# A change to a kernel

A Trainium2 kernel in raw Bass. Each change is traced through the code before it is run; then its result is given, and at the end why.

## The inputs

From the reference program:

~~~python
kernel_name = 'mk_early_fusion_d1_tok_img1024_r4_4a8fe6'
~~~

The reference program's inputs, by name, type and shape:

~~~text
x: float32 [16, 3, 96, 96]
txt: float32 [16, 32, 256]
L0_tok_W: float32 [768, 256]
L0_tok_b: float32 [256]
L0_tok_cls_token: float32 [1, 1, 256]
L0_tok_pos_embedding: float32 [1, 37, 256]
L0_tok_gamma: float32 [256]
L0_tok_beta: float32 [256]
L0_attn_Wq: float32 [256, 256]
L0_attn_bq: float32 [256]
L0_attn_Wk: float32 [256, 256]
L0_attn_bk: float32 [256]
L0_attn_Wv: float32 [256, 256]
L0_attn_bv: float32 [256]
L0_attn_Wg: float32 [256, 256]
L0_attn_bg: float32 [256]
L0_attn_Wo: float32 [256, 256]
L0_attn_bo: float32 [256]
L0_attn_gamma: float32 [256]
L0_attn_beta: float32 [256]
L0_ffn_w1s: float32 [256, 1024]
L0_ffn_w2s: float32 [256, 1024]
L0_ffn_w3s: float32 [1024, 256]
L0_ffn_W1: float32 [8, 256, 1024]
L0_ffn_W2: float32 [8, 256, 1024]
L0_ffn_W3: float32 [8, 1024, 256]
L0_ffn_Wg: float32 [256, 8]
~~~

## The kernel

This version passes the check below. Parts that the changes do not touch are left out, as marked.

~~~python
from contextlib import ExitStack
import concourse.bass as bass
import numpy as np
from concourse import mybir
F32 = mybir.dt.float32
F32R = mybir.dt.float32r
I32 = mybir.dt.int32
ALU = mybir.AluOpType
ACT = mybir.ActivationFunctionType
AX = mybir.AxisListType
P = 128
EPS = 1e-5
DECAY = 0.99
HEADS = 16
DH = 16
PATCH = 16
GB = 4
E_ROUTED = 8
ROWS = 128
def shapes_of(B, C, HW, S_TXT, D, F):
    z = {}
    z["B"], z["C"], z["HW"], z["D"], z["F"] = B, C, HW, D, F
    z["HP"] = HW // PATCH
    z["NP"] = z["HP"] ** 2
    z["NC"] = z["NP"] + 1
    z["S"] = z["NC"] + S_TXT
    z["T"] = B * z["S"]
    z["NG"] = B // GB
# ... lines 29 to 31 left out
def constants(z):
    S = z["S"]
    n_thr = -(-z["T"] // ROWS)
    cols, parts = {}, []
    def put(name, a):
        full = np.zeros((P, a.shape[1]), np.float32)
        full[:a.shape[0]] = a
        at = sum(x.shape[1] for x in parts)
        cols[name] = (at, at + a.shape[1])
        parts.append(full)
    put("ident", np.eye(P, dtype=np.float32))
# ... lines 43 to 46 left out
    decay = np.power(np.float32(DECAY), np.maximum(diff, 0), dtype=np.float32)
    put("decay", np.where(diff >= 0, decay / np.float32(DH ** 0.5), 0).astype(np.float32))
# ... lines 49 to 55 left out
    head = np.arange(P) // DH
# ... lines 57 to 59 left out
def build(nc, a, out, z, cols):
    B, C, D, F, S, NC, NP, HP, HW, T = (z[k] for k in ("B", "C", "D", "F", "S", "NC", "NP", "HP", "HW", "T"))
    NG, SH, MAXR = z["NG"], z["SH_TILES"], z["MAX_ROUTED"]
    KD = D // P
    KX = C * PATCH * PATCH // P
    GS = GB * S
    QR = HP * B
    XH = HP // 2 * QR
    ZP = 84
    HALF = F // 2
    FC = HALF // P
    WCOLS = KD * F
    E = E_ROUTED
    NTHR = cols["thr"][1] - cols["thr"][0]
    X_ROWS = (SH + MAXR + 2) * ROWS
    xs = nc.dram_tensor("xs", (X_ROWS, D), F32, kind="Internal").ap()
    ys = nc.dram_tensor("ys", ((SH + MAXR) * ROWS, D), F32, kind="Internal").ap()
    hs = nc.dram_tensor("hs", (SH * ROWS, D), F32, kind="Internal").ap()
    row_d = nc.dram_tensor("row_d", (SH * ROWS, 1), I32, kind="Internal").ap()
    with ExitStack() as ctx:
# ... lines 80 to 84 left out
        def sb(name, shape, dt=F32, at=kept):
            size = -(-int(np.prod(shape[1:])) * 4 // 64) * 64
            assert at[0] + size <= at[1], f"no room for {name}: {at}"
            at[0] += size
            return nc.alloc_sbuf_tensor_at(name, shape, dt, offset=at[0] - size)
# ... lines 90 to 94 left out
        w_parts = sb("w_parts", [P, 2, 2, 3 * WCOLS], F32R, at=[base, base + 4 * part])
# ... lines 96 to 100 left out
        def cst(name, n=P):
            lo, hi = cols[name]
            return const[0:n, lo:hi]
        rest = list(kept)
        fronts = [spare, list(rest)]
        def front_sb(name, shape, dt=F32):
            size = -(-int(np.prod(shape[1:])) * 4 // 64) * 64
# ... lines 108 to 114 stand in the diff
        zero = front_sb("zero", [ZP, D])
        w_tok = front_sb("w_tok", [P, KX, D])
        w_q, w_k, w_v, w_g, w_o = (front_sb(n, [P, KD, D]) for n in ("w_q", "w_k", "w_v", "w_g", "w_o"))
        w_r = front_sb("w_r", [P, KD, E])
        vec_rows = front_sb("vec_rows", [6 * KD, P])
        vec = front_sb("vec", [P, 6 * KD])
        row_bias = front_sb("row_bias", [NC, D])
        gam_b = front_sb("gam_b", [NC, D])
        bet_b = front_sb("bet_b", [NC, D])
# ... lines 124 to 126 left out
        tokT_all = front_sb("tokT_all", [P, KD, B, NC])
        tokT = front_sb("tokT", [P, KD, GB, S])
        tok = front_sb("tok", [NC, GB, D])
        xn = front_sb("xn", [S, GB, D])
        xnT = front_sb("xnT", [P, KD, GS])
        qq = front_sb("qq", [P, KD, GB, 2, S])
        kT = front_sb("kT", [P, KD, GS])
        vv = front_sb("vv", [S, GB, D])
        gate = front_sb("gate", [P, KD, GS])
        pr = front_sb("pr", [S, 2, HEADS, S])
        rn = front_sb("rn", [S, GB, D])
        uT = front_sb("uT", [P, KD, GS])
        h2 = front_sb("h2", [S, GB, D])
        xn2 = front_sb("xn2", [S, GB, D])
# ... lines 141 to 147 stand in the diff
        pick = front_sb("pick", [S, B, E])
        tot = front_sb("tot", [S, E, B])
        cin = front_sb("cin", [S, E, B])
        cex = front_sb("cex", [S, E, B])
        cnt = front_sb("cnt", [S, E])
        over = front_sb("over", [S, E, NTHR])
        tiles = front_sb("tiles", [S, E])
# ... lines 155 to 163 left out
        xr = sb("xr", [ROWS, D], at=rear)
        xT_hi = sb("xT_hi", [P, KD, ROWS], F32R, at=rear)
        xT_lo = sb("xT_lo", [P, KD, ROWS], F32R, at=rear)
        gl = sb("gl", [ROWS, 2, HALF], at=rear)
        hid = sb("hid", [ROWS, 2, HALF], at=rear)
        hT_hi = sb("hT_hi", [P, 2, FC, ROWS], F32R, at=rear)
        hT_lo = sb("hT_lo", [P, 2, FC, ROWS], F32R, at=rear)
        y_sb = sb("y_sb", [ROWS, 2, D], at=rear)
        row_t = sb("row_t", [ROWS, SH], I32, at=rear)
        h_fl = sb("h_fl", [ROWS, SH, D], at=rear)
        ysh = sb("ysh", [ROWS, SH, D], at=rear)
        yg = sb("yg", [ROWS, SH, D], at=rear)
        pS = ps("pS", [P, 4, 512])
        pT = ps("pT", [P, 2, 512])
        pV = ps("pV", [P, 2, 512])
        pU = [(pS[:, 0, :], pS[:, 1, :]), (pS[:, 2, :], pS[:, 3, :])]
        pH = [pT[:, 0, :], pT[:, 1, :]]
        pY, pX = pV[:, 0, 0:D], pV[:, 1, 0:KD * ROWS]
# ... lines 182 to 188 stand in the diff
        for n in lns:
            for k in ("st", "mv", "sd", "r", "nmr"):
                s[f"{n}_{k}"] = sem(f"{n}_{k}")
        x_in = a["x"]
# ... lines 193 to 195 left out
        def _(sp):
# ... lines 197 to 205 left out
            sp.dma_start(tok[0:1, 0, :], a["cls"][0]).then_inc(s["rest_in"], 16)
            sp.dma_start(gam_b[:, :], a["tg"].partition_broadcast(NC)).then_inc(s["rest_in"], 16)
            sp.dma_start(bet_b[:, :], a["tb"].partition_broadcast(NC)).then_inc(s["rest_in"], 16)
            sp.dma_start(bv_b[:, :], a["bv"].partition_broadcast(S)).then_inc(s["rest_in"], 16)
            sp.dma_start(bo_b[:, :], a["bo"].partition_broadcast(S)).then_inc(s["rest_in"], 16)
            sp.dma_start(h[NC:S, :, :], a["txt"].rearrange("b t d -> t b d")).then_inc(s["txt_in"], 16)
            for w, v in ((w_q, "Wq"), (w_k, "Wk"), (w_v, "Wv"), (w_g, "Wg"), (w_o, "Wo"), (w_r, "Wr")):
# ... lines 213 to 240 left out
        def _(pool):
# ... lines 242 to 248 left out
            pool.dma_start(xs[T:X_ROWS, :].rearrange("(c p) d -> p c d", p=ZP),
                           zero[:, :].unsqueeze(1).to_broadcast([ZP, n, D])).then_inc(s["zero_out"], 16)
            n = MAXR - E
            pool.dma_start(ys[(SH + E) * ROWS:, :].rearrange("(p c) d -> p c d", c=2 * n),
                           zero[0:ROWS // 2, :].unsqueeze(1).to_broadcast([ROWS // 2, 2 * n, D])).then_inc(s["zero_y"], 16)
            pool.wait_ge(s["rest_in"], 112)
            pool.wait_ge(s["txt_in"], 16)
            def residual_bias(g):
                pool.wait_ge(s["ht_ok"], g + 1)
                pool.wait_ge(s["h2_st"], 16 * g)
                pool.wait_ge(s["xn2_ok"], g)
                pool.tensor_tensor(h2[:, :, :], h[:, bass.ds(g * GB, GB), :],
                                   bo_b[:, :].unsqueeze(1).to_broadcast([S, GB, D]), ALU.add).then_inc(s["hb_ok"], 1)
# ... lines 262 to 271 left out
            pool.wait_ge(s["rows_ok"], 1)
            pool.wait_ge(s["xn2_cp"], 16 * NG)
# ... lines 274 to 277 left out
            pool.dma_start(row_d[0:T, :].rearrange("(b t) o -> t (b o)", t=S), rows_sb[0:S, :],
                           allow_slow_non_contiguous=True).then_inc(s["row_st"], 16)
            pool.wait_ge(s["row_st"], 16)
# ... lines 281 to 297 left out
        def _(pe):
            ident = cst("ident")
            def mm(o, l, r, start, stop):
                return pe.matmul(o, l, r, start=start, stop=stop)
            banks = [pS[:, r, :] for r in range(4)] + [pT[:, 0, :], pT[:, 1, :], pV[:, 0, :], pV[:, 1, :]]
            def x1():
                for j in range(2 * KX):
# ... lines 305 to 312 left out
                    for q in range(HP // 2):
                        wp = j % 2 * (HP // 2) + q
                        at = wp * PATCH * PATCH + (k % 2) * P
                        last = pe.transpose(banks[j % 8][:, q * QR:(q + 1) * QR], img_p[:, k // 2, at:at + P],
                                            ident[0:QR, 0:QR])
                    last.then_inc(s["xtr"], 1)
            def x2():
                pe.wait_ge(s["pt_act"], 4)
                pe.wait_ge(s["pt_dve"], 4)
                for k in range(KX):
                    pe.wait_ge(s["pt_act"], k + 1)
                    pe.wait_ge(s["pt_dve"], k + 1)
                    for m in range(KD):
                        for hf in range(2):
                            last = mm(banks[4 + 2 * m + hf][:, 0:XH], w_tok[:, k, m * P:(m + 1) * P],
                                      pt[:, k, hf * XH:(hf + 1) * XH], k == 0, k == KX - 1)
                last.then_inc(s["tokmm"], 1)
# ... lines 330 to 428 stand in the diff
            pe.wait_ge(s["vecs_in"], 96)
            pe.transpose(pV[:, 0, 0:6 * KD], vec_rows[:, :], ident[0:6 * KD, 0:6 * KD]).then_inc(s["vec_t"], 1)
            pe.wait_ge(s["vec_ok"], 1)
            x1()
            pe.wait_ge(s["rest_in"], 112)
            x2()
            pe.wait_ge(s["emb_act"], 1)
            pe.wait_ge(s["emb_dve"], 1)
# ... lines 437 to 458 stand in the diff
            mm(pV[0:S, 1, 0:B * E], cst("ones", S)[:, 0:S], picks, True, True).then_inc(s["count_mm"], 1)
            def x_transpose(t):
                pe.wait_ge(s["xr_in"], 16 * t + 16)
                for m in range(KD):
                    last = pe.transpose(pX[:, m * ROWS:(m + 1) * ROWS], xr[:, m * P:(m + 1) * P], ident)
                last.then_inc(s["xt"], 1)
            def up(hf, par, name):
                for k in range(KD):
                    xh, xl = xT_hi[:, k, :], xT_lo[:, k, :]
                    for part, st, w in ((xh, True, w_hi), (xh, False, w_lo), (xl, False, w_hi)):
                        for j in range(2):
                            at = j * WCOLS + k * F + hf * HALF
                            last = mm(pU[hf][j], part, w[:, par, at:at + HALF],
                                      k == 0 and st, k == KD - 1 and part is xl)
                last.then_inc(s[name], 1)
            def hid_transpose(hf, name):
                for c in range(FC):
                    last = pe.transpose(pH[hf][:, c * P:(c + 1) * P], hid[:, hf, c * P:(c + 1) * P], ident)
                last.then_inc(s[name], 1)
            def down(hf, par):
                for c in range(FC):
                    at = 2 * WCOLS + (hf * FC + c) * D
                    for n, (l, w) in enumerate(((hT_hi, w_hi), (hT_hi, w_lo), (hT_lo, w_hi))):
                        last = mm(pY, l[:, hf, c, :], w[:, par, at:at + D], hf == 0 and c == 0 and n == 0,
                                  hf == 1 and c == FC - 1 and n == 2)
                return last
            def slot(t, e, par, e1, par1, first=False, final=False):
# ... lines 486 to 492 left out
                if not first:
# ... lines 494 to 504 left out
                if not first:
# ... lines 506 to 511 left out
            slot(0, 0, 0, 0, 0, first=True)
# ... lines 513 to 515 left out
            pe.wait_ge(s["tab_ok"], 1)
            nt = pe.value_load(tab[0:1, MAXR + 1:MAXR + 2], min_val=SH + E - 1, max_val=SH + MAXR - 1) + 1
            with pe.Fori(SH, nt) as t:
                e1 = pe.value_load(tab[0:1, bass.ds(t - SH, 1)], min_val=0, max_val=E)
                e = pe.value_load(tab[0:1, bass.ds(t - SH + 1, 1)], min_val=1, max_val=E)
                slot(t, e, bass.ds(e % 2, 1), e1, bass.ds(e1 % 2, 1))
# ... lines 522 to 533 stand in the diff
                                          scale=l["r"][0:n, b:b + 1])
                last.then_inc(s[done], 1)
            def regroup(c):
                act.wait_ge(s["img_in"], 16 * HP)
                act.activation(img_p[:, c, :].rearrange("q (wp r v) -> q wp r v", r=PATCH, v=PATCH),
                           img[:, c, :].rearrange("q (r wp v) -> q wp r v", r=PATCH, v=PATCH), ACT.Copy).then_inc(s["imgp_act"], 1)
            def x1():
                for j in range(0, 2 * KX, 2):
                    act.wait_ge(s["xtr"], j + 1)
                    act.activation(pt[:, j // 2, 0:XH], ([pS[:, r, :] for r in range(4)] + [pT[:, 0, :], pT[:, 1, :],
                                   pV[:, 0, :], pV[:, 1, :]])[j % 8][:, 0:XH], ACT.Copy).then_inc(s["pt_act"], 1)
                act.wait_ge(s["tokmm"], 1)
                act.wait_ge(s["vec_ok"], 1)
                for hf in range(2):
                    dst = tokT_all[:, 0, :, 1:NC].rearrange("p b (hp wp) -> p wp hp b", wp=HP)
                    last = act.activation(dst[:, hf * HP // 2:(hf + 1) * HP // 2],
                                          pT[:, hf, 0:XH].rearrange("p (wp hp b) -> p wp hp b", hp=HP, b=B),
                                          ACT.Identity, bias=vec[:, 0:1])
                last.then_inc(s["emb_act"], 1)
            def x2(g):
# ... lines 554 to 587 stand in the diff
                norm("l2", lambda b: h2[:, b, :], xn2, "xn2_ok", S, g)
                hrows = hs[0:T, :].rearrange("(b t) d -> t b d", t=S)
                act.dma_start(hrows[:, bass.ds(g * GB, GB), :], h2[:, :, :]).then_inc(s["h2_st"], 16)
# ... lines 591 to 600 stand in the diff
            act.wait_ge(s["eps_set"], 1)
            regroup(1)
            x1()
            act.wait_ge(s["emb_act"], 1)
            act.wait_ge(s["emb_dve"], 1)
# ... lines 606 to 635 stand in the diff
                act.wait_ge(s["xt"], t + 1)
                act.activation(xT_hi[:, :, :].rearrange("p k n -> p (k n)"), pX, ACT.Copy).then_inc(s["xhi"], 1)
            def slot(t, split=None, first=False, final=False, gated=False):
# ... lines 639 to 642 left out
                if not first:
                    act.wait_ge(s["tr1"], t)
                    act.wait_ge(s["y_mm"], t - 1)
                    act.activation(hT_hi[:, 1, :, :].rearrange("p c n -> p (c n)"), pH[1], ACT.Copy).then_inc(s["hi1"], 1)
# ... lines 647 to 656 left out
                if not first:
                    act.wait_ge(s["y_mm"], t)
                    y_at = bass.ds((t + 1) % 2, 1)
                    act.wait_ge(s["y_st"], 16 * (t - 1))
                    act.activation(y_sb[:, y_at, :].rearrange("p a d -> p (a d)"), pY, ACT.Copy).then_inc(s["y_ev"], 1)
                    act.wait_ge(s["y_ev"], t)
                    act.dma_start(ys[bass.ds((t - 1) * ROWS, ROWS), :],
                                  y_sb[:, y_at, :].rearrange("p a d -> p (a d)")).then_inc(s["last_st" if final else "y_st"], 16)
                if not final:
                    act.wait_ge(s["tr0"], t + 1)
                    act.activation(hT_hi[:, 0, :, :].rearrange("p c n -> p (c n)"), pH[0], ACT.Copy).then_inc(s["hi0"], 1)
                if split:
                    split(1)
            act.wait_ge(s["xn2_st"], 16 * NG)
            act.wait_ge(s["zero_out"], 16)
            act.wait_ge(s["zero_y"], 16)
            act.wait_ge(s["tab_ok"], 1)
            act.wait_ge(s["h2_st"], 16 * NG)
# ... lines 675 to 680 left out
            slot(0, split=split_first, first=True)
# ... lines 682 to 686 left out
            act.wait_ge(s["tab_ok"], 1)
            nt = act.value_load(tab[0:1, MAXR + 1:MAXR + 2], min_val=SH + E - 1, max_val=SH + MAXR - 1) + 1
            with act.Fori(SH, nt) as t:
                e1 = act.value_load(tab[0:1, bass.ds(t - SH, 1)], min_val=0, max_val=E)
                e = act.value_load(tab[0:1, bass.ds(t - SH + 1, 1)], min_val=1, max_val=E)
# ... lines 692 to 696 left out
                def split_dyn(k, m):
                    act.wait_ge(s[f"w{m}_in"], 16 * k + 16)
                    act.activation(w_hi[:, bass.ds(k % 2, 1), m * WCOLS:(m + 1) * WCOLS].rearrange("p a n -> p (a n)"),
                                   raw[m][:, :], ACT.Copy).then_inc(s["wsp_hi"], 1)
                slot(t, split=split_next)
# ... lines 702 to 714 stand in the diff
            def recip(name, n, g, with_mean=True):
                l = lns[name]
                dve.wait_ge(s[name + "_sd"], g + 1)
                dve.reciprocal(l["r"][0:n, :], l["sd"][0:n, :]).then_inc(s[name + "_r"], 1)
                if with_mean:
                    dve.wait_ge(s[name + "_r"], g + 1)
                    dve.scalar_tensor_tensor(out=l["nmr"][0:n, :], in0=l["mv"][0:n, :, 0], scalar=-1.0,
                                             in1=l["r"][0:n, :], op0=ALU.mult, op1=ALU.mult).then_inc(s[name + "_nmr"], 1)
# ... lines 723 to 726 left out
            def x1():
                for j in range(1, 2 * KX, 2):
                    dve.wait_ge(s["xtr"], j + 1)
                    bank = (pS[:, j % 8, :] if j % 8 < 4 else (pT if j % 8 < 6 else pV)[:, j % 2, :])
                    dve.tensor_copy(pt[:, j // 2, XH:2 * XH], bank[:, 0:XH]).then_inc(s["pt_dve"], 1)
                dve.wait_ge(s["tokmm"], 1)
                for hf in range(2):
                    dst = tokT_all[:, 1, :, 1:NC].rearrange("p b (hp wp) -> p wp hp b", wp=HP)
                    last = dve.tensor_scalar(dst[:, hf * HP // 2:(hf + 1) * HP // 2],
                                             pV[:, hf, 0:XH].rearrange("p (wp hp b) -> p wp hp b", hp=HP, b=B),
                                             vec[:, 1:2], None, ALU.add)
                last.then_inc(s["emb_dve"], 1)
            def x3(g):
                dve.wait_ge(s["tok_t"], g + 1)
                dve.tensor_tensor(tok[:, :, :], pT[0:NC, :, :].rearrange("t a (b d) -> t (a b) d", d=D),
                                  row_bias[:, :].unsqueeze(1).to_broadcast([NC, GB, D]), ALU.add).then_inc(s["tok_ok"], 1)
            def x4a(g):
                dve.wait_ge(s["tok_ok"], g + 1)
# ... lines 745 to 765 stand in the diff
            def x6(g):
                dve.wait_ge(s["xn_t"], 2 * g + 2)
                dve.wait_ge(s["g_mm"], 2 * g)
                dve.tensor_copy(xnT[:, 1, :], pT[:, 1, 0:GS]).then_inc(s["xnT_dve"], 1)
            def x7(g):
                dve.wait_ge(s["sc"], GB * g)
                for m in range(KD):
                    dve.wait_ge(s["q_mm"], 2 * g + m + 1)
                    for o, which in enumerate(("even", "odd")):
                        last = dve.tensor_scalar(qq[:, m, :, o, :], pS[:, 2 + m, 0:GS].rearrange("p (b t) -> p b t", b=GB),
                                                 vec[:, KD + m:KD + m + 1], cst(which), ALU.add, ALU.mult)
                last.then_inc(s["q_ok"], 1)
                dve.wait_ge(s["v_mm"], g + 1)
                dve.wait_ge(s["pv"], GB * g)
                dve.tensor_tensor(vv[:, :, :], pT[0:S, :, :].rearrange("t a (b d) -> t (a b) d", d=D),
                                  bv_b[:, :].unsqueeze(1).to_broadcast([S, GB, D]), ALU.add).then_inc(s["v_ok"], 1)
            def y1(g, b):
                dve.wait_ge(s["sc"], GB * g + b + 1)
                if b >= 2:
                    dve.wait_ge(s["pv"], GB * g + b - 1)
                dve.tensor_tensor(pr[:, b % 2, :, :].rearrange("t (r m) s -> t r m s", r=4),
# ... lines 787 to 795 stand in the diff
                dve.tensor_tensor(uT[:, :, :], uT[:, :, :], gate[:, :, :], ALU.mult).then_inc(s["u_ok"], 1)
# ... lines 797 to 814 stand in the diff
            dve.wait_ge(s["rest_in"], 112)
            dve.tensor_tensor(row_bias[0:1, :], row_bias[0:1, :], tok[0:1, 0, :], ALU.add).then_inc(s["cls_ok"], 1)
            regroup(0)
            regroup(2)
            x1()
            dve.wait_ge(s["cls_ok"], 1)
# ... lines 821 to 858 stand in the diff
                ins.then_inc(s["route"], 1)
                dve.wait_ge(s["route"], n[0])
            dve.wait_ge(s["lg_ok"], NG)
            be = [S, B, E]
            then(dve.tensor_reduce(mx[:, :], lg[:, :, :], AX.X, ALU.max))
            then(dve.tensor_tensor(eq[:, :, :], lg[:, :, :], mx[:, :].unsqueeze(2).to_broadcast(be), ALU.is_equal))
            then(dve.scalar_tensor_tensor(out=posm[:, :, :], in0=eq[:, :, :], scalar=-float(E),
                                          in1=cst("expert_late", S).unsqueeze(1).to_broadcast(be),
                                          op0=ALU.mult, op1=ALU.add))
            then(dve.tensor_reduce(idx[:, :], posm[:, :, :], AX.X, ALU.min))
            dve.tensor_tensor(pick[:, :, :], cst("expert", S).unsqueeze(1).to_broadcast(be),
                              idx[:, :].unsqueeze(2).to_broadcast(be), ALU.is_equal).then_inc(s["pick_ok"], 1)
            dve.wait_ge(s["count_mm"], 1)
            then(dve.tensor_copy(tot[:, :, :], pV[0:S, 1, 0:B * E].rearrange("t (b e) -> t e b", e=E)))
            fl = "t e b -> t (e b)"
            then(dve.tensor_tensor_scan(cin[:, :, :].rearrange(fl), cst("ones", S)[:, 0:B * E], tot[:, :, :].rearrange(fl),
                                        0.0, ALU.mult, ALU.add))
            then(dve.tensor_tensor(cex[:, :, :], cin[:, :, :], tot[:, :, :], ALU.subtract))
            then(dve.tensor_tensor(cnt[:, :], cin[:, :, B - 1], cex[:, :, 0], ALU.subtract))
            then(dve.tensor_tensor(over[:, :, :], cnt[:, :].unsqueeze(2).to_broadcast([S, E, NTHR]),
                                   cst("thr", S).unsqueeze(1).to_broadcast([S, E, NTHR]), ALU.is_gt))
            then(dve.tensor_reduce(tiles[:, :], over[:, :, :], AX.X, ALU.add))
            then(dve.tensor_tensor_scan(tin[:, :], cst("ones", S)[:, 0:E], tiles[:, :], 0.0, ALU.mult, ALU.add))
            then(dve.tensor_tensor(tex[:, :], tin[:, :], tiles[:, :], ALU.subtract))
            then(dve.scalar_tensor_tensor(out=delta[:, :], in0=tex[:, :], scalar=float(ROWS), in1=cex[:, :, 0],
                                          op0=ALU.mult, op1=ALU.subtract))
            then(dve.tensor_tensor(pos[:, :, :].rearrange("t b e -> t e b"), cex[:, :, :],
                                   delta[:, :].unsqueeze(2).to_broadcast([S, E, B]), ALU.add))
            then(dve.tensor_tensor(posm[:, :, :], pos[:, :, :], pV[0:S, 0, 0:B * E].rearrange("t (b e) -> t b e", e=E), ALU.add))
            then(dve.tensor_tensor(pos[:, :, :], posm[:, :, :], pick[:, :, :], ALU.mult))
            then(dve.tensor_reduce(row_f[:, :], pos[:, :, :], AX.X, ALU.add))
            dve.tensor_scalar(rows_sb[0:S, :], row_f[:, :], float(SH * ROWS), None, ALU.add).then_inc(s["rows_ok"], 1)
# ... lines 891 to 895 left out
            dve.tensor_copy(tab[0:1, :], tab_f[:, :]).then_inc(s["tab_ok"], 1)
# ... lines 897 to 908 left out
            def hidden(hf, t):
                dve.wait_ge(s[f"g{hf}"], t + 1)
                dve.wait_ge(s[f"tr{hf}"], t)
                dve.tensor_tensor(hid[:, hf, :], pU[hf][1], gl[:, hf, :], ALU.mult).then_inc(s[f"hid{hf}"], 1)
# ... lines 913 to 934 left out
            dve.wait_ge(s["tab_ok"], 1)
# ... lines 936 to 947 left out
            for c in range(SH):
                n_r = min(ROWS, T - c * ROWS)
                dve.tensor_tensor(ysh[0:n_r, c, :], ysh[0:n_r, c, :], h_fl[0:n_r, c, :], ALU.add).then_inc(s["sum1"], 1)
            dve.wait_ge(s["gathered"], 16 * SH)
            for c in range(SH):
                n_r = min(ROWS, T - c * ROWS)
                dve.wait_ge(s["sum1"], c + 1)
                dve.tensor_tensor(h_fl[0:n_r, c, :], ysh[0:n_r, c, :], yg[0:n_r, c, :], ALU.add).then_inc(s["sum2"], 1)
# ... lines 956 to 961 left out
def kernel(**inputs):
# ... lines 963 to 966 left out
    B, C, H, _ = arrays["x"].shape
# ... lines 968 to 974 left out
~~~

## The check

Each version is built for the chip and then run in the instruction-level simulator with its race detector on. The run must end, and the outputs must be finite and agree with the reference within bounds. A version can fail by a data race, a semaphore race, a deadlock, NaN or inf, wrong values, a read of memory that it has not written, or a refusal by the build. The simulator fills memory that was never written with NaN and refuses most reads of bytes that still belong to an earlier tile. The race detector takes semaphore waits and drains, with what follows from them, as order. Queue order serves between TensorE's matmuls and transposes, except in the row-tile case below; on another engine it does not order a compute instruction's write after an earlier compute instruction's read, whatever the distance. It also counts as data races, when nothing orders them, two engines on one PSUM bank and 32-partition quadrant, reads included; two matmuls from different row tiles of one tiling mode into one bank and quadrant; and two Pool instructions in which different Q7 cores both read or both write the same 16 partitions, the cores being counted from each operand's start partition. A wait on an engine's compute instruction covers its earlier compute instructions. Most reads of SBUF or PSUM bytes last written under another tensor's name are refused, padding included.

## Change 1, to the kernel above

~~~diff
--- before.py
+++ after.py
@@ -108,7 +108,7 @@
             at = next(x for x in fronts if x[0] + size <= x[1])
             return sb(name, shape, dt, at=at)
         eps = front_sb("eps", [P, 1])
-        tick = front_sb("tick", [1, 1])
+        tick = front_sb("tick", [1, 5])
         even = [base, base + 2 * part]
         img = sb("img", [QR, C, PATCH * HW], at=even)
         img_p = sb("img_p", [QR, C, PATCH * HW], at=even)
@@ -141,7 +141,7 @@
         x2T = front_sb("x2T", [P, KD, GS])
         lg = front_sb("lg", [S, B, E])
         lns = {n: {k: front_sb(f"{n}_{k}s", [S, GB] + w) for k, w in
-                   (("st", [6]), ("mv", [2]), ("sd", []), ("r", []), ("nmr", []))} for n in ("lt", "lx", "lr", "l2")}
+                   (("st", [6]), ("mv", [2]), ("sd", []), ("r", []), ("nmr", []), ("tick", []))} for n in ("lt", "lx", "lr", "l2")}
         mx = front_sb("mx", [S, B])
         eq = front_sb("eq", [S, B, E])
         idx = front_sb("idx", [S, B])
@@ -182,7 +182,7 @@
         names = """zero_y last_st cls_ok const_in attn_in vecs_in txt_in img_in rest_in w0_in w1_in w2_in eps_set col_set zero_set zero_out
             vec_t vec_ok xtr pt_act pt_dve tokmm tokT_ok imgp_act imgp_dve emb_act emb_dve tok_t tok_ok ht_c ht_ok xn_ok xn_t xnT_act xnT_dve
             q_mm k_mm v_mm g_mm q_ok k_ok v_ok g_ok sc p_ok pv rn_ok rn_t z_ok u_ok o_mm hb_ok h2_ok xn2_ok
-            h2_st xn2_st xn2_cp x2_t x2T_act x2T_dve lg_mm lg_ok pick_ok count_mm route rows_ok tab_ok row_st
+            h2_st xn2_st xn2_cp x2_t x2T_ok lg_mm lg_ok pick_ok count_mm route rows_ok tab_ok row_st
             scattered wsp_hi wsp_lo12 wsp_lo3 xr_in xt xhi xlo u0 u1 g0 g1 hid0 hid1 tr0 tr1 hi0 hi1 lo0 lo1
             y_mm y_ev y_st row_in h_in ysh_in gathered sum1 sum2 out_st""".split()
         s = {n: sem(n) for n in names}
@@ -330,99 +330,94 @@
             def x3(g):
                 pe.wait_ge(s["tokT_ok"], g + 1)
                 pe.wait_ge(s["v_ok"], g)
-                if not isinstance(g, int) or g > 1:
-                    pe.wait_ge(s["x2T_dve"], g - 1)
-                    pe.wait_ge(s["x2T_act"], g - 1)
                 for b in range(GB):
                     for m in range(KD):
                         at = (b % 2) * D + m * P
                         last = pe.transpose(pT[0:S, b // 2, at:at + P], tokT[:, m, b, :], ident)
                 last.then_inc(s["tok_t"], 1)
-            def transposes(src, name):
+            def transposes(bank, src, name):
                 for m in range(KD):
                     for b in range(GB):
-                        last = pe.transpose(pT[:, m, b * S:(b + 1) * S], src[:, b, m * P:(m + 1) * P], ident[0:S, 0:S])
+                        last = pe.transpose(bank[:, m, b * S:(b + 1) * S], src[:, b, m * P:(m + 1) * P], ident[0:S, 0:S])
                     last.then_inc(s[name], 1)
             def x6(g):
                 pe.wait_ge(s["xn_ok"], g + 1)
-                transposes(xn, "xn_t")
-            def project(bank, w, name):
+                if not isinstance(g, int) or g > 1:
+                    pe.wait_ge(s["lg_ok"], g - 1)
+                transposes(pT, xn, "xn_t")
+            def project(g, banks, w, name):
                 for m in range(KD):
                     for k in range(KD):
-                        last = mm(pS[:, bank + m, 0:GS], w[:, k, m * P:(m + 1) * P], xnT[:, k, :], k == 0, k == KD - 1)
+                        last = mm(banks[:, m, 0:GS], w[:, k, m * P:(m + 1) * P], xnT[:, k, :], k == 0, k == KD - 1)
                     last.then_inc(s[name], 1)
-            def x7(g):
+            def to_tokens(bank, left, w, name):
+                for b in range(GB):
+                    for k in range(KD):
+                        last = mm(bank[0:S, b // 2, (b % 2) * D:(b % 2 + 1) * D], left[:, k, b * S:(b + 1) * S],
+                                  w[:, k, :], k == 0, k == KD - 1)
+                last.then_inc(s[name], 1)
+            def x7_qkv(g):
                 pe.wait_ge(s["xnT_act"], g + 1)
                 pe.wait_ge(s["xnT_dve"], g + 1)
-                project(2, w_q, "q_mm")
-                pe.wait_ge(s["h2_ok"], g)
-                project(0, w_k, "k_mm")
-                pe.wait_ge(s["z_ok"], g)
+                pe.wait_ge(s["p_ok"], GB * g)
+                project(g, pS[:, 2:4, :], w_q, "q_mm")
+                project(g, pS[:, 0:2, :], w_k, "k_mm")
+                to_tokens(pT, xnT, w_v, "v_mm")
+            def x7_gate(g):
+                pe.wait_ge(s["q_ok"], g + 1)
+                project(g, pS[:, 2:4, :], w_g, "g_mm")
+            def scores(g, b):
+                if b == 0:
+                    pe.wait_ge(s["q_ok"], g + 1)
+                    pe.wait_ge(s["k_ok"], g + 1)
+                    pe.wait_ge(s["g_ok"], g + 1)
+                else:
+                    pe.wait_ge(s["p_ok"], GB * g + b)
+                for m in range(KD):
+                    for r in range(4):
+                        q = slice(32 * r, 32 * r + 32)
+                        last = mm(pS[0:S, r, m * 2 * S:(m + 1) * 2 * S], kT[q, m, b * S:(b + 1) * S],
+                                  qq[q, m, b, :, :], True, True)
+                last.then_inc(s["sc"], 1)
+            def retain(g, b):
+                pe.wait_ge(s["p_ok"], GB * g + b + 1)
+                if b == 0:
+                    pe.wait_ge(s["v_ok"], g + 1)
+                    pe.wait_ge(s["h2_ok"], g)
+                for hd in range(HEADS):
+                    m, r, o = hd // 8, hd % 8 // 2, hd % 2
+                    last = mm(pV[0:S, b // 2, (b % 2) * D + hd * DH:(b % 2) * D + (hd + 1) * DH],
+                              pr[:, b % 2, r * 4 + m * 2 + o, :], vv[:, b, hd * DH:(hd + 1) * DH], True, True)
+                last.then_inc(s["pv"], 1)
+            def y1(g, between):
+                for b in range(GB + 1):
+                    if b < GB:
+                        scores(g, b)
+                    if b:
+                        retain(g, b - 1)
+                    if b in between:
+                        between[b]()
+            def y3(g):
+                pe.wait_ge(s["rn_ok"], g + 1)
+                transposes(pV, rn, "rn_t")
+            def y4(g):
+                pe.wait_ge(s["u_ok"], g + 1)
+                to_tokens(pV, uT, w_o, "o_mm")
+            def y6_transpose(g, last=False):
+                pe.wait_ge(s["xn2_ok"], g + 1)
+                pe.wait_ge(s["v_ok"], min(g + 2, NG) if isinstance(g, int) else g + 2)
+                if last:
+                    pe.wait_ge(s["lg_ok"], g)
+                elif isinstance(g, int) and g == NG - 2:
+                    pass
+                else:
+                    pe.wait_ge(s["tok_ok"], g + 3)
+                transposes(pT, xn2, "x2_t")
+            def y6_logits(g):
+                pe.wait_ge(s["x2T_ok"], g + 1)
                 for b in range(GB):
                     for k in range(KD):
-                        last = mm(pT[0:S, b // 2, (b % 2) * D:(b % 2 + 1) * D], xnT[:, k, b * S:(b + 1) * S],
-                                  w_v[:, k, :], k == 0, k == KD - 1)
-                last.then_inc(s["v_mm"], 1)
-                pe.wait_ge(s["rn_ok"], g)
-                for m in range(KD):
-                    for k in range(KD):
-                        last = mm(pV[:, m, 0:GS], w_g[:, k, m * P:(m + 1) * P], xnT[:, k, :], k == 0, k == KD - 1)
-                    last.then_inc(s["g_mm"], 1)
-            def y1(g):
-                pe.wait_ge(s["q_ok"], g + 1)
-                pe.wait_ge(s["k_ok"], g + 1)
-                pe.wait_ge(s["lg_ok"], g)
-                def scores(b):
-                    if b:
-                        pe.wait_ge(s["p_ok"], GB * g + b)
-                    for m in range(KD):
-                        for r in range(4):
-                            q = slice(32 * r, 32 * r + 32)
-                            last = mm(pS[0:S, r, m * 2 * S:(m + 1) * 2 * S], kT[q, m, b * S:(b + 1) * S],
-                                      qq[q, m, b, :, :], True, True)
-                    last.then_inc(s["sc"], 1)
-                def retain(b):
-                    pe.wait_ge(s["p_ok"], GB * g + b + 1)
-                    if b == 0:
-                        pe.wait_ge(s["v_ok"], g + 1)
-                        pe.wait_ge(s["g_ok"], g + 1)
-                    for hd in range(HEADS):
-                        m, r, o = hd // 8, hd % 8 // 2, hd % 2
-                        last = mm(pV[0:S, b // 2, (b % 2) * D + hd * DH:(b % 2) * D + (hd + 1) * DH],
-                                  pr[:, b % 2, r * 4 + m * 2 + o, :], vv[:, b, hd * DH:(hd + 1) * DH], True, True)
-                    last.then_inc(s["pv"], 1)
-                scores(0)
-                for b in range(1, GB):
-                    scores(b)
-                    retain(b - 1)
-                retain(GB - 1)
-            def y3(g, last=False):
-                pe.wait_ge(s["rn_ok"], g + 1)
-                if not last:
-                    pe.wait_ge(s["xnT_act"], g + 2)
-                    pe.wait_ge(s["xnT_dve"], g + 2)
-                else:
-                    pe.wait_ge(s["x2T_act"], g)
-                    pe.wait_ge(s["x2T_dve"], g)
-                transposes(rn, "rn_t")
-            def y4(g):
-                pe.wait_ge(s["u_ok"], g + 1)
-                for b in range(GB):
-                    for k in range(KD):
-                        last = mm(pS[0:S, b // 2, (b % 2) * D:(b % 2 + 1) * D], uT[:, k, b * S:(b + 1) * S],
-                                  w_o[:, k, :], k == 0, k == KD - 1)
-                last.then_inc(s["o_mm"], 1)
-            def y6(g, last=False):
-                pe.wait_ge(s["xn2_ok"], g + 1)
-                if not last:
-                    pe.wait_ge(s["v_ok"], g + 2)
-                    pe.wait_ge(s["q_ok"], g + 2)
-                transposes(xn2, "x2_t")
-                pe.wait_ge(s["x2T_act"], g + 1)
-                pe.wait_ge(s["x2T_dve"], g + 1)
-                for b in range(GB):
-                    for k in range(KD):
-                        last = mm(pS[0:S, 3, b * E:(b + 1) * E], x2T[:, k, b * S:(b + 1) * S], w_r[:, k, :],
+                        last = mm(pT[0:S, 0, b * E:(b + 1) * E], x2T[:, k, b * S:(b + 1) * S], w_r[:, k, :],
                                   k == 0, k == KD - 1)
                 last.then_inc(s["lg_mm"], 1)
             pe.wait_ge(s["const_in"], 16)
@@ -437,22 +432,26 @@
             x3(0)
             x6(0)
             pe.wait_ge(s["attn_in"], 96)
-            x7(0)
-            def step(i):
-                x3(i + 1)
-                y1(i)
+            x7_qkv(0)
+            x7_gate(0)
+            def step(i, first=False):
+                if first:
+                    y1(i, {0: lambda: x3(i + 1)})
+                else:
+                    y1(i, {0: lambda: x3(i + 1), 1: lambda: y6_transpose(i - 1), 2: lambda: y6_logits(i - 1)})
                 x6(i + 1)
+                x7_qkv(i + 1)
                 y3(i)
+                x7_gate(i + 1)
                 y4(i)
-                x7(i + 1)
-                y6(i)
-            step(0)
+            step(0, first=True)
             with pe.Fori(1, NG - 1) as i:
                 step(i)
-            y1(NG - 1)
-            y3(NG - 1, last=True)
+            y1(NG - 1, {1: lambda: y6_transpose(NG - 2), 2: lambda: y6_logits(NG - 2)})
+            y3(NG - 1)
             y4(NG - 1)
-            y6(NG - 1, last=True)
+            y6_transpose(NG - 1, last=True)
+            y6_logits(NG - 1)
             pe.wait_ge(s["pick_ok"], 1)
             picks = pick[:, :, :].rearrange("t b e -> t (b e)")
             mm(pV[0:S, 0, 0:B * E], cst("earlier", S), picks, True, True)
@@ -522,12 +521,12 @@
             slot(nt, E, 0, E, 0, final=True)
         @block.scalar
         def _(act):
-            def norm(name, src, dst, done, n, g):
+            def deviation(name, n, g):
                 l = lns[name]
                 act.wait_ge(s[name + "_mv"], g + 1)
                 act.activation(l["sd"][0:n, :], l["mv"][0:n, :, 1], ACT.Sqrt, bias=eps[0:n, :]).then_inc(s[name + "_sd"], 1)
-                if dst is None:
-                    return
+            def norm(name, src, dst, done, n, g):
+                l = lns[name]
                 act.wait_ge(s[name + "_nmr"], g + 1)
                 for b in range(GB):
                     last = act.activation(dst[:, b, :], src(b), ACT.Identity, bias=l["nmr"][0:n, b:b + 1],
@@ -554,34 +553,39 @@
                 act.wait_ge(s["tok_t"], g)
                 act.activation(tokT[:, :, :, 0:NC], tokT_all[:, :, bass.ds(g * GB, GB), :], ACT.Copy).then_inc(s["tokT_ok"], 1)
             def x5(g):
+                deviation("lx", S, g)
                 act.wait_ge(s["xn_t"], 2 * g)
                 norm("lx", lambda b: h[:, bass.ds(g * GB + b, 1), :].rearrange("t b d -> t (b d)"), xn, "xn_ok", S, g)
             def x6(g):
                 act.wait_ge(s["xn_t"], 2 * g + 1)
                 act.wait_ge(s["g_mm"], 2 * g)
                 act.activation(xnT[:, 0, :], pT[:, 0, 0:GS], ACT.Copy).then_inc(s["xnT_act"], 1)
-            def x7(g):
+            def x7_keys(g):
                 act.wait_ge(s["sc"], GB * g)
                 for m in range(KD):
                     act.wait_ge(s["k_mm"], 2 * g + m + 1)
                     last = act.activation(kT[:, m, :], pS[:, m, 0:GS], ACT.Identity, bias=vec[:, 2 * KD + m:2 * KD + m + 1])
                 last.then_inc(s["k_ok"], 1)
+            def x7_gate(g):
                 act.wait_ge(s["u_ok"], g)
                 for m in range(KD):
                     act.wait_ge(s["g_mm"], 2 * g + m + 1)
-                    last = act.activation(gate[:, m, :], pV[:, m, 0:GS], ACT.Sigmoid, bias=vec[:, 3 * KD + m:3 * KD + m + 1])
+                    last = act.activation(gate[:, m, :], pS[:, 2 + m, 0:GS], ACT.Sigmoid,
+                                          bias=vec[:, 3 * KD + m:3 * KD + m + 1])
                 last.then_inc(s["g_ok"], 1)
             def y2(g):
+                deviation("lr", S, g)
                 act.wait_ge(s["rn_t"], 2 * g)
                 norm("lr", lambda b: pV[0:S, b // 2, (b % 2) * D:(b % 2 + 1) * D], rn, "rn_ok", S, g)
             def y3(g):
                 act.wait_ge(s["o_mm"], g)
                 for m in range(KD):
                     act.wait_ge(s["rn_t"], 2 * g + m + 1)
-                    last = act.activation(uT[:, m, :], pT[:, m, 0:GS], ACT.Identity,
+                    last = act.activation(uT[:, m, :], pV[:, m, 0:GS], ACT.Identity,
                                           scale=vec[:, 4 * KD + m:4 * KD + m + 1], bias=vec[:, 5 * KD + m:5 * KD + m + 1])
                 last.then_inc(s["z_ok"], 1)
             def y5(g):
+                deviation("l2", S, g)
                 act.wait_ge(s["xn2_st"], 16 * g)
                 act.wait_ge(s["xn2_cp"], 16 * g)
                 act.wait_ge(s["x2_t"], 2 * g)
@@ -591,10 +595,16 @@
                 act.wait_ge(s["xn2_ok"], g + 1)
                 act.dma_start(tokens[:, bass.ds(g * GB, GB), :], xn2[:, :, :]).then_inc(s["xn2_st"], 16)
                 act.dma_start(h[0:S, bass.ds(g * GB, GB), :], xn2[:, :, :]).then_inc(s["xn2_cp"], 16)
-            def y6(g):
-                act.wait_ge(s["x2_t"], 2 * g + 1)
+            def y6_transposed(g):
                 act.wait_ge(s["lg_mm"], g)
-                act.activation(x2T[:, 0, :], pT[:, 0, 0:GS], ACT.Copy).then_inc(s["x2T_act"], 1)
+                for m in range(KD):
+                    act.wait_ge(s["x2_t"], 2 * g + m + 1)
+                    last = act.activation(x2T[:, m, :], pT[:, m, 0:GS], ACT.Copy)
+                last.then_inc(s["x2T_ok"], 1)
+            def y6_logits(g):
+                act.wait_ge(s["lg_mm"], g + 1)
+                act.activation(lg[:, bass.ds(g * GB, GB), :].rearrange("t b e -> t (b e)"), pT[0:S, 0, 0:GB * E],
+                               ACT.Copy).then_inc(s["lg_ok"], 1)
             def split_hi(k, m, par):
                 act.wait_ge(s[f"w{m}_in"], 16 * k + 16)
                 act.activation(w_hi[:, par, m * WCOLS:(m + 1) * WCOLS], raw[m][:, :], ACT.Copy).then_inc(s["wsp_hi"], 1)
@@ -606,30 +616,39 @@
             act.wait_ge(s["col_set"], 1)
             x2(0)
             act.wait_ge(s["txt_in"], 16)
-            norm("lt", None, None, None, NC, 0)
+            deviation("lt", NC, 0)
             x5(0)
             x6(0)
             act.wait_ge(s["vec_ok"], 1)
-            x7(0)
-            def step(i):
+            x7_keys(0)
+            x7_gate(0)
+            def step(i, first=False):
                 x2(i + 1)
-                norm("lt", None, None, None, NC, i + 1)
+                if not first:
+                    y5(i - 1)
+                deviation("lt", NC, i + 1)
+                if not first:
+                    y6_transposed(i - 1)
+                    y6_logits(i - 1)
                 x5(i + 1)
                 x6(i + 1)
                 y2(i)
+                x7_keys(i + 1)
                 y3(i)
-                x7(i + 1)
-                y5(i)
-                y6(i)
-            step(0)
+                x7_gate(i + 1)
+            step(0, first=True)
             with act.Fori(1, NG - 1) as i:
                 step(i)
+            y5(NG - 2)
+            y6_transposed(NG - 2)
+            y6_logits(NG - 2)
             for m in range(3):
                 split_hi(0, m, 0)
             y2(NG - 1)
             y3(NG - 1)
             y5(NG - 1)
-            y6(NG - 1)
+            y6_transposed(NG - 1)
+            y6_logits(NG - 1)
             def load_rows(t):
                 act.dma_start(xr[:, :], xs[bass.ds(t * ROWS, ROWS), :]).then_inc(s["xr_in"], 16)
             def x_hi(t):
@@ -702,13 +721,15 @@
             slot(nt, final=True)
         @block.vector
         def _(dve):
-            def stats(name, src, n, g):
+            def sums(name, src, n, batches):
+                for b in batches:
+                    last = dve.bn_stats(lns[name]["st"][0:n, b, :], src(b))
+                return last
+            def stats(name, src, n, g, batches=range(GB)):
                 l = lns[name]
-                for b in range(GB):
-                    last = dve.bn_stats(l["st"][0:n, b, :], src(b))
-                last.then_inc(s[name + "_st"], 1)
+                sums(name, src, n, batches).then_inc(s[name + "_st"], 1)
                 dve.wait_ge(s[name + "_st"], g + 1)
-                dve.memset(tick[:, :], 0.0)
+                dve.memset(l["tick"][0:1, :], 0.0)
                 for b in range(GB):
                     last = dve.bn_aggr(l["mv"][0:n, b, :], l["st"][0:n, b, :])
                 last.then_inc(s[name + "_mv"], 1)
@@ -745,21 +766,21 @@
                 stats("lt", lambda b: tok[:, b, :], NC, g)
             def x4b(g):
                 recip("lt", NC, g, with_mean=False)
-                l = lns["lt"]
-                dve.wait_ge(s["lt_r"], g + 1)
                 for b in range(GB):
-                    last = dve.scalar_tensor_tensor(out=tok[:, b, :], in0=tok[:, b, :], scalar=l["mv"][0:NC, b, 0:1],
+                    last = dve.scalar_tensor_tensor(out=tok[:, b, :], in0=tok[:, b, :], scalar=lns["lt"]["mv"][0:NC, b, 0:1],
                                                     in1=gam_b[:, :], op0=ALU.subtract, op1=ALU.mult)
                 last.then_inc(s["ht_c"], 1)
+            def x4c(g):
+                dve.wait_ge(s["lt_r"], g + 1)
                 dve.wait_ge(s["ht_c"], g + 1)
                 for b in range(GB):
                     last = dve.scalar_tensor_tensor(
                         out=h[0:NC, bass.ds(g * GB + b, 1), :].rearrange("t b d -> t (b d)"), in0=tok[:, b, :],
-                        scalar=l["r"][0:NC, b:b + 1], in1=bet_b[:, :], op0=ALU.mult, op1=ALU.add)
+                        scalar=lns["lt"]["r"][0:NC, b:b + 1], in1=bet_b[:, :], op0=ALU.mult, op1=ALU.add)
                 last.then_inc(s["ht_ok"], 1)
             def x5a(g):
                 dve.wait_ge(s["ht_ok"], g + 1)
-                dve.memset(tick[:, :], 0.0)
+                dve.memset(tick[:, 1:2], 0.0)
                 stats("lx", lambda b: h[:, bass.ds(g * GB + b, 1), :].rearrange("t b d -> t (b d)"), S, g)
             def x5b(g):
                 recip("lx", S, g)
@@ -787,9 +808,16 @@
                                   pS[0:S, :, 0:4 * S].rearrange("t r (m s) -> t r m s", m=4),
                                   cst("decay", S).unsqueeze(1).unsqueeze(1).to_broadcast([S, 4, 4, S]), ALU.mult)\
                     .then_inc(s["p_ok"], 1)
-            def y2(g):
+            def retained(b):
+                return pV[0:S, b // 2, (b % 2) * D:(b % 2 + 1) * D]
+            def y2a(g):
+                dve.wait_ge(s["pv"], GB * g + GB // 2)
+                dve.memset(tick[:, 2:3], 0.0)
+                sums("lr", retained, S, range(GB // 2))
+            def y2b(g):
                 dve.wait_ge(s["pv"], GB * g + GB)
-                stats("lr", lambda b: pV[0:S, b // 2, (b % 2) * D:(b % 2 + 1) * D], S, g)
+                dve.memset(tick[:, 3:4], 0.0)
+                stats("lr", retained, S, g, range(GB // 2, GB))
                 recip("lr", S, g)
             def y3(g):
                 dve.wait_ge(s["z_ok"], g + 1)
@@ -797,18 +825,16 @@
             def y4(g):
                 dve.wait_ge(s["o_mm"], g + 1)
                 dve.wait_ge(s["hb_ok"], g + 1)
-                dve.tensor_tensor(h2[:, :, :], pS[0:S, 0:2, :].rearrange("t a (b d) -> t (a b) d", d=D), h2[:, :, :],
+                dve.tensor_tensor(h2[:, :, :], pV[0:S, :, :].rearrange("t a (b d) -> t (a b) d", d=D), h2[:, :, :],
                                   ALU.add).then_inc(s["h2_ok"], 1)
-            def y5(g):
+            def y5a(g):
                 dve.wait_ge(s["h2_ok"], g + 1)
-                stats("l2", lambda b: h2[:, b, :], S, g)
+                dve.memset(tick[:, 4:5], 0.0)
+                sums("l2", lambda b: h2[:, b, :], S, range(GB // 2))
+            def y5b(g):
+                stats("l2", lambda b: h2[:, b, :], S, g, range(GB // 2, GB))
+            def y5c(g):
                 recip("l2", S, g)
-            def y6(g):
-                dve.wait_ge(s["x2_t"], 2 * g + 2)
-                dve.tensor_copy(x2T[:, 1, :], pT[:, 1, 0:GS]).then_inc(s["x2T_dve"], 1)
-                dve.wait_ge(s["lg_mm"], g + 1)
-                dve.tensor_copy(lg[:, bass.ds(g * GB, GB), :], pS[0:S, 3, 0:GB * E].rearrange("t (b e) -> t b e", e=E))\
-                    .then_inc(s["lg_ok"], 1)
             dve.wait_ge(s["vec_t"], 1)
             dve.tensor_copy(vec[:, :], pV[:, 0, 0:6 * KD]).then_inc(s["vec_ok"], 1)
             dve.wait_ge(s["vec_ok"], 1)
@@ -821,38 +847,52 @@
             x3(0)
             x4a(0)
             x4b(0)
+            x4c(0)
             dve.wait_ge(s["txt_in"], 16)
             x5a(0)
             x5b(0)
             x6(0)
             x7(0)
-            def step(i):
+            def step(i, first=False):
+                y1(i, 0)
+                if not first:
+                    y5a(i - 1)
+                    y5b(i - 1)
                 x3(i + 1)
-                y1(i, 0)
+                y1(i, 1)
+                if not first:
+                    y5c(i - 1)
                 x4a(i + 1)
-                y1(i, 1)
+                y1(i, 2)
                 x4b(i + 1)
-                y1(i, 2)
+                x4c(i + 1)
+                y1(i, 3)
                 x5a(i + 1)
-                y1(i, 3)
                 x5b(i + 1)
-                y2(i)
+                y2a(i)
                 x6(i + 1)
+                y2b(i)
+                x7(i + 1)
                 y3(i)
                 y4(i)
-                x7(i + 1)
-                y5(i)
-                y6(i)
-            step(0)
+            assert GB == 4
+            step(0, first=True)
             with dve.Fori(1, NG - 1) as i:
                 step(i)
-            for b in range(GB):
-                y1(NG - 1, b)
-            y2(NG - 1)
+            y1(NG - 1, 0)
+            y5a(NG - 2)
+            y5b(NG - 2)
+            y1(NG - 1, 1)
+            y5c(NG - 2)
+            y1(NG - 1, 2)
+            y1(NG - 1, 3)
+            y2a(NG - 1)
+            y2b(NG - 1)
             y3(NG - 1)
             y4(NG - 1)
-            y5(NG - 1)
-            y6(NG - 1)
+            y5a(NG - 1)
+            y5b(NG - 1)
+            y5c(NG - 1)
             n = [0]
             def then(ins):
                 n[0] += 1
~~~

### Trace

1. The hunks in order.
 - `tick` grows to [1, 5], and each `lns` entry gains its own `tick` [S, GB].
 - `x2T_act`/`x2T_dve` become the single semaphore `x2T_ok`.
 - PE: gate moves from pV to pS banks 2-3, `rn` transposes and `w_o` products to pV, and logits from pS bank 3 to pT bank 0. y6(i-1) is delayed into y1(i), and waits are rewritten.
 - ACT: `deviation` is split from `norm`; it takes over both x2T halves and `lg`; y5/y6 run one step later.
 - DVE: stats are split in halves (y2a/y2b, y5a/y5b/y5c), x4c is split off, `h2` is read from pV, and the step is reordered.

2. Names and space. `tick` of 5 floats is 20 bytes, padded to 64 as before. Four new 64-byte tiles add 256 bytes per partition. The total cannot be formed because the limits are in omitted lines. The semaphore loop lists `("st", "mv", "sd", "r", "nmr")`, so no key for `tick` is wanted. All printed uses of the two removed names are replaced.

3. pT, by hand for a middle trip i. `x3(i+1)` waits `v_ok >= i+1`, so vv(i) has been read. Its two x2T waits are gone. Is an x2T or logit read still open? The previous trip's `x6(i)` waited for `lg_ok >= i-1`, and those reads precede v_mm(i), so none is.
 - `y6_transpose(i-1)` waits `xn2_ok >= i`, `v_ok >= i+1` and `tok_ok >= i+2`. The last is exactly the DVE read of group i+1's tokens.
 - ACT copies bank m after `x2_t >= 2(i-1)+m+1`, so it reads bank 0 while PE writes bank 1.
 - `y6_logits` writes bank 0 after `x2T_ok >= i`, and ACT reads it and increments `lg_ok` to i.
 - `x6(i+1)` waits `lg_ok >= i`.
 - For g = 1 the wait is skipped and nothing has been logged yet; `xn_ok >= 2` already follows tok_ok(1).
 - In the tail, `y6_transpose(NG-2)` waits `v_ok >= NG`, and the last one waits `lg_ok >= NG-1`. pT closes.

4. pS. `x7_qkv(i+1)` waits `p_ok >= 4(i+1)`, so all score reads of group i are done. The old h2 and logit users have left pS. Gate waits `q_ok >= i+2`, so DVE has left banks 2-3; ACT may still read keys in banks 0-1, which are different banks. `scores(g, 0)` waits q_ok, k_ok and g_ok. Each score bank r is written only from row tile 32r, and later batches wait p_ok, so no cross-tile pair is exposed.

5. pV. `retain(g, 0)` waits `h2_ok >= g`, the last DVE read. Does y2a read under a PE write? It waits `pv >= 4g+2` and reads batches 0-1, bank 0 (`b // 2`); PE is then writing batches 2-3, bank 1. The PSUM page of the Trainium skill makes bank × quadrant the collision unit, so this is clean. y2b waits `pv >= 4g+4`. ACT's norm waits `lr_nmr`, after all DVE stats. PE's y3 waits rn_ok. ACT reads bank m after `rn_t`, y4 waits u_ok (after z_ok), and DVE reads h2 after o_mm. Matmul groups in one bank follow one another to completion, so clearing of written bits hurts no open sum.

6. Deadlock, middle trip. PE: scores 0, x3(i+1), scores 1, retain 0, y6_transpose(i-1). The last needs xn2_ok = i. That needs ACT y5(i-1), which needs l2_mv from DVE y5b (after y1(i,0)) and l2_nmr from y5c (after x3 and y1(i,1)). Scores 1 precedes the transpose on PE, so DVE reaches y5c.
 - ACT then does `deviation("lt")`, fed by x4a, which comes before y1(i,2). Then y6_transposed runs, and PE can go through scores 2, retain 1 and logits.
 - DVE x4b needs lt_sd, already given. Scores 3 comes after the logits, which need x2T_ok only.
 - x5(i+1), x6(i+1), then y2(i): DVE x6 precedes y2b, and PE's four retains precede x6. qkv(i+1) feeds x7 and x7_keys. PE y3 needs rn_ok, which ACT produces before keys. PE gate needs q_ok; ACT gate needs u_ok from DVE y3, which follows x7.
 - Pool `residual_bias(i)` needs `h2_st >= 16i` and `xn2_ok >= i`, both from y5(i-1) in trip i, ahead of DVE y4(i). No cycle.

7. First and last trips. In step 0 the y5/y6 calls are skipped on all three engines. At the end ACT runs y5, y6_transposed, y6_logits for NG-2 before y2(NG-1); DVE runs y5a/b after y1(NG-1,0) and y5c after y1(NG-1,1); PE has both pieces in `between` 1 and 2. The counts agree: lg_ok reaches NG, as DVE's routing waits. The `split_hi` calls wait on `w{m}_in`; the issuing lines are omitted.

8. DVE reads after its own writes. x4b reads `mv` without the old `lt_r` wait. Recip in x4b waits `lt_sd >= g+1`, which ACT gives only after lt_mv, so `mv` has landed. x4c reads `r` after `lt_r` and tok after `ht_c`. y2a's and y5a's `bn_stats` have no increment; the later `lr_st`/`l2_st` wait covers earlier DVE instructions, so `bn_aggr` is safe. y5a itself waits h2_ok.

9. DVE and ACT writes after earlier reads. `tok` in x3(i+1) against x4c(i): x5a(i) waited ht_ok. `st` rewritten in y2a: the previous aggregate was covered by lr_sd. l2 `mv` against the previous nmr read: y5a's h2_ok wait covers it. `pr` slots 0-1 against the previous group's retains 2-3: y2b waited pv = 4i. ACT rewrites of `sd` follow the next `_mv`, which covers the earlier reciprocal. `x2T` waits `lg_mm >= g`; `xn2` waits x2_t, xn2_st, xn2_cp; `gate` waits `u_ok`; `xnT` waits `g_mm >= 2g`, and gate is the last reader of xnT on PE.

10. The tick bytes. Could two memsets of one byte run unordered? Each column is used by at most one site, and every repeat is a full trip away with self-waits such as `lr_st` or `ht_ok` between. Each family's tick is followed by its `_sd` wait before reuse.

11. Operands and values. ACT reads pT and writes SBUF `lg`, contiguous 32 floats per partition, which is legal. `pV[0:S, :, :]` as GB·D equals the old `pS[0:S, 0:2, :]` shape. `gate` in y3 is ordered: z(g) follows gate(g) on ACT, and the z_ok wait covers it.

12. Weighing. No access or cycle was left open. The riskiest new access is the pT sharing between delayed x2T/logits and the next group's tokens, closed by `pe.wait_ge(s["tok_ok"], g + 3)` and `pe.wait_ge(s["lg_ok"], g - 1)`. Remaining doubt lies in omitted lines and the small space growth. The forecast is a pass.

Verdict before the run: it passes the check (chance of passing: 87 in 100).

### Result

The version passed the check.

## Why change 1 passed

A near version failed with a data race:

~~~text
PsumBankConflict: PSUM bank conflict (core 0): PE WRITE(pS) and the earlier PE WRITE(pS) both use PSUM bank 0, partitions 0-31, and nothing orders them: the earlier instruction is PE instruction #98 and engine PE is only synchronized with PE instructions through #97. PSUM collision: two Tensor Engine matmuls from different row tiles (stationary operands at SBUF partitions 0 and 32, tiling mode 32x128) write the same PSUM bank quadrant (partitions 0-68 and 0-68) without ordering. The PE array runs different row tiles of one tiling mode concurrently; on trn2 this is NRT error 1004 (PSUM_COLLISION) at 4 or more fp32 columns per matmul and silently wrong sums at 1-2 columns.
[cut]
~~~

From that version to this one (the hunks that bear on the fault; 15 others are left out):

~~~diff
--- before.py
+++ after.py
@@ -16,5 +16,4 @@
 PATCH = 16
 GB = 4
-SLOTS = 2
 E_ROUTED = 8
 ROWS = 128
@@ -369,37 +367,35 @@
                 pe.wait_ge(s["q_ok"], g + 1)
                 project(g, pS[:, 2:4, :], w_g, "g_mm")
-            def scores(g, n):
-                b, m = n // KD, n % KD
-                if n == 0:
+            def scores(g, b):
+                if b == 0:
                     pe.wait_ge(s["q_ok"], g + 1)
                     pe.wait_ge(s["k_ok"], g + 1)
                     pe.wait_ge(s["g_ok"], g + 1)
-                if n >= SLOTS:
-                    pe.wait_ge(s["p_ok"], HALVES * g + n - SLOTS + 1)
-                for r in range(4):
-                    q = slice(32 * r, 32 * r + 32)
-                    last = mm(pS[0:S, n % SLOTS * 2 + r // 2, r % 2 * 2 * S:(r % 2 + 1) * 2 * S], kT[q, m, b * S:(b + 1) * S], qq[q, m, b, :, :], True, True)
+                else:
+                    pe.wait_ge(s["p_ok"], GB * g + b)
+                for m in range(KD):
+                    for r in range(4):
+                        q = slice(32 * r, 32 * r + 32)
+                        last = mm(pS[0:S, r, m * 2 * S:(m + 1) * 2 * S], kT[q, m, b * S:(b + 1) * S],
+                                  qq[q, m, b, :, :], True, True)
                 last.then_inc(s["sc"], 1)
-            def retain(g, n):
-                b, m = n // KD, n % KD
-                pe.wait_ge(s["p_ok"], HALVES * g + n + 1)
-                if n == 0:
+            def retain(g, b):
+                pe.wait_ge(s["p_ok"], GB * g + b + 1)
+                if b == 0:
                     pe.wait_ge(s["v_ok"], g + 1)
                     pe.wait_ge(s["h2_ok"], g)
-                for j in range(HEADS // KD):
-                    at = m * P + j * DH
-                    last = mm(pV[0:S, b // 2, (b % 2) * D + at:(b % 2) * D + at + DH], pr[:, n % SLOTS, j, :],
-                              vv[:, b, at:at + DH], True, True)
+                for hd in range(HEADS):
+                    m, r, o = hd // 8, hd % 8 // 2, hd % 2
+                    last = mm(pV[0:S, b // 2, (b % 2) * D + hd * DH:(b % 2) * D + (hd + 1) * DH],
+                              pr[:, b % 2, r * 4 + m * 2 + o, :], vv[:, b, hd * DH:(hd + 1) * DH], True, True)
                 last.then_inc(s["pv"], 1)
-            def y1(g, after_scores=(), after_retain=()):
-                for n in range(HALVES + 1):
-                    if n < HALVES:
-                        scores(g, n)
-                        if n in after_scores:
-                            after_scores[n]()
-                    if n >= 1:
-                        retain(g, n - 1)
-                        if n - 1 in after_retain:
-                            after_retain[n - 1]()
+            def y1(g, between):
+                for b in range(GB + 1):
+                    if b < GB:
+                        scores(g, b)
+                    if b:
+                        retain(g, b - 1)
+                    if b in between:
+                        between[b]()
             def y3(g):
                 pe.wait_ge(s["rn_ok"], g + 1)
@@ -802,25 +798,24 @@
                 last.then_inc(s["q_ok"], 1)
                 dve.wait_ge(s["v_mm"], g + 1)
-                dve.wait_ge(s["pv"], HALVES * g)
+                dve.wait_ge(s["pv"], GB * g)
                 dve.tensor_tensor(vv[:, :, :], pT[0:S, :, :].rearrange("t a (b d) -> t (a b) d", d=D),
                                   bv_b[:, :].unsqueeze(1).to_broadcast([S, GB, D]), ALU.add).then_inc(s["v_ok"], 1)
-            def y1(g, n):
-                dve.wait_ge(s["sc"], HALVES * g + n + 1)
-                if n >= SLOTS:
-                    dve.wait_ge(s["pv"], HALVES * g + n - SLOTS + 1)
-                a = n % SLOTS * 2
-                dve.tensor_tensor(pr[:, n % SLOTS, :, :].rearrange("t (a j) s -> t a j s", a=2),
-                                  pS[0:S, a:a + 2, 0:4 * S].rearrange("t a (j s) -> t a j s", j=4),
-                                  cst("decay", S).unsqueeze(1).unsqueeze(1).to_broadcast([S, 2, 4, S]), ALU.mult)\
+            def y1(g, b):
+                dve.wait_ge(s["sc"], GB * g + b + 1)
+                if b >= 2:
+                    dve.wait_ge(s["pv"], GB * g + b - 1)
+                dve.tensor_tensor(pr[:, b % 2, :, :].rearrange("t (r m) s -> t r m s", r=4),
+                                  pS[0:S, :, 0:4 * S].rearrange("t r (m s) -> t r m s", m=4),
+                                  cst("decay", S).unsqueeze(1).unsqueeze(1).to_broadcast([S, 4, 4, S]), ALU.mult)\
                     .then_inc(s["p_ok"], 1)
             def retained(b):
                 return pV[0:S, b // 2, (b % 2) * D:(b % 2 + 1) * D]
             def y2a(g):
-                dve.wait_ge(s["pv"], HALVES * g + HALVES // 2)
-                dve.memset(tick[:, :], 0.0)
+                dve.wait_ge(s["pv"], GB * g + GB // 2)
+                dve.memset(tick[:, 2:3], 0.0)
                 sums("lr", retained, S, range(GB // 2))
             def y2b(g):
-                dve.wait_ge(s["pv"], HALVES * g + HALVES)
-                dve.memset(tick[:, :], 0.0)
+                dve.wait_ge(s["pv"], GB * g + GB)
+                dve.memset(tick[:, 3:4], 0.0)
                 stats("lr", retained, S, g, range(GB // 2, GB))
                 recip("lr", S, g)
~~~

The place most easily broken is the score matmuls. In `scores`, each `r` takes the 32-row slice `q = slice(32 * r, 32 * r + 32)`, so the four matmuls of one `m` come from four row tiles. The target `pS[0:S, r, m * 2 * S:(m + 1) * 2 * S]` gives each row tile its own bank. The second `m` returns to bank r from the same row tile, and the next batch waits `p_ok`.

The near version wrote `pS[0:S, n % SLOTS * 2 + r // 2, ...]`. With `SLOTS = 2` and even n, r = 0 and r = 1 both land in bank 0, in different columns and with no wait between them. The message fits: PE WRITE(pS) twice, bank 0, stationary operands at partitions 0 and 32, mode 32x128, output partitions 0-68. It prints #98 but neither source line nor n, so the first half (n = 0) is likely.

The deciding rule is in the message and in the Trainium skill's PSUM page: two row tiles of one tiling mode may not write one bank and quadrant unordered, disjoint columns included; TensorE queue order does not cover it. The message and that page also agree on error 1004 at 4 or more columns. Neither version was run on a chip.

The trace in hindsight. Step 4 decided it, by giving each row tile its own bank and noting the `p_ok` wait. One phrase there is false: "Each score bank r is written only from row tile 32r". The q, k and gate projections also write pS banks 0-3, with full 128-row operands; the `q_ok`, `k_ok` and `g_ok` waits before batch 0, and `p_ok >= GB * g` before the next projections, order them against the scores. Step 12 named the pT sharing as riskiest, while the near version broke in pS. Steps 2 and 7 rested partly on omitted lines (space limits, the weight loads); the pass settles both for the build and simulator.

To carry over. When score matmuls with 32-row operands are repacked into fewer PSUM banks, list bank against row tile for every r: two row tiles of one tiling mode in one bank and quadrant need a wait or an explicit drain between them, even at disjoint columns.
